# A change to a kernel

A Trainium2 kernel in raw Bass. Each change is traced through the code before it is run; then its result is given, and at the end why.

## The inputs

From the reference program:

~~~python
kernel_name = 'mk_seq_postln_d1_jaxref_r8_d94f27'
~~~

The reference program's inputs, by name, type and shape:

~~~text
L0_attn_hidden_states: float32 [1, 1024, 512]
L0_attn_in_proj_w: float32 [18560, 512]
L0_attn_conv_w: float32 [10240, 1, 4]
L0_attn_conv_b: float32 [10240]
L0_attn_dt_bias: float32 [128]
L0_attn_A_log: float32 [128]
L0_attn_D: float32 [128]
L0_attn_norm_w: float32 [8192]
L0_attn_out_proj_w: float32 [512, 8192]
L0_ffn_weight: float32 [512, 512]
L0_ffn_bias: float32 [512]
~~~

## The kernel

This version passes the check below. Parts that the changes do not touch are left out, as marked.

~~~python
from contextlib import ExitStack
import concourse.bass as bass
import concourse.mybir as mybir
import numpy as np
F32 = mybir.dt.float32
I32 = mybir.dt.int32
BF16 = mybir.dt.bfloat16
ALU = mybir.AluOpType
ACT = mybir.ActivationFunctionType
AX_X = mybir.AxisListType.X
P = 128
L, HID, NH, HD, G, NS, KC = 1024, 512, 128, 64, 8, 128, 4
DIN = NH * HD
NCH = L // P
KH = HID // P
UPG = DIN // G // P
HPG = NH // G
UNITS = G * UPG
HALF = L // 2
EPS = 1e-5
# ... lines 21 to 26 stand in the diff
        items.append("x")
    if v >= 5 or (v == 0 and not first):
        items.append("a")
    elif v and not first:
        items.append("o")
    items.append("z")
    if v in (2, 4) and not last:
        items.append("bc")
    if v == 0 and not first:
        items.append("var")
    if v == UPG - 1 and not last:
        items += ["cb", "bn"]
    return items
PROLOGUE_ITEMS = ["b", "c", "x", "cb", "bn"]
ITEMS_PER_GROUP = sum(len(bank_items(v, False, False)) for v in range(UPG))
BANK_BASE = (len(PROLOGUE_ITEMS) + sum(len(bank_items(v, True, False)) for v in range(UPG))
             - ITEMS_PER_GROUP)
EPILOGUE_ITEMS = ["a", "var"] + ["o"] * 4
def bank_count(g, v, item, first, last, nth=0):
    base = len(PROLOGUE_ITEMS) if first else ITEMS_PER_GROUP * g + BANK_BASE
    before = sum(len(bank_items(u, first, last)) for u in range(v))
    if v == UPG:
        return base + before + EPILOGUE_ITEMS.index(item) + nth + 1
    return base + before + bank_items(v, first, last).index(item) + 1
class Event:
    def __init__(self, sem, per=1, start=0):
        self.sem, self.per, self.start = sem, per, start
    def at(self, n, i=None):
        i = self.per if i is None else i + 1
        return self.per * (n - self.start) + i
def build(nc, a):
    with ExitStack() as ctx:
        def sb(name, shape, dt=F32):
            return ctx.enter_context(nc.sbuf_tensor(name, shape, dt))
        def psum(name, cols):
            return ctx.enter_context(nc.psum_tensor(name, [P, cols], F32))
        def sem(name):
            return ctx.enter_context(nc.semaphore(name))
# ... lines 65 to 67 left out
        acc = sb("acc", [P, NCH, HID])
        accg = sb("accg", [P, NCH, HID])
        raw = sb("raw", [P, 2 * HID])
        rawo = sb("rawo", [P, HID])
        ws = sb("ws", [P, 2, 2, 2, HID], BF16)
        wo = sb("wo", [P, 2, UPG, HID], BF16)
        ys = sb("ys", [P, 2, UPG, L], BF16)
        bcraw = sb("bcraw", [P, HID])
# ... lines 76 to 104 left out
        ones = sb("ones", [P, 1])
# ... lines 106 to 112 left out
        bank_full = [sem("bank0_full"), sem("bank1_full")]
        bank_free = [sem("bank0_free"), sem("bank1_free")]
        raw_in, rawo_in, par_in = sem("raw_in"), sem("rawo_in"), sem("par_in")
        bcraw_in, bcpar_in = sem("bcraw_in"), sem("bcpar_in")
        csg_in, hp_in, hpc_in = sem("csg_in"), sem("hp_in"), sem("hpc_in")
        w_hi = sem("w_hi")
        wsplit = event("wsplit", 1, -1)
# ... lines 120 to 135 left out
        states = event("states")
# ... lines 137 to 161 left out
        w_sets, wo_w, pars, bc_w, bc_pars = a["w_sets"], a["wo_w"], a["pars"], a["bc_w"], a["bc_pars"]
# ... lines 163 to 168 left out
        fw = ws[:].rearrange("p a b c n -> p (a b c n)").bitcast(F32).rearrange("p (o n) -> p o n", o=4)
        fbias = bcraw[:]
        fwx = xT[:].rearrange("p a t -> p (a t)").rearrange("p (o n) -> p o n", o=4)
        fres = [zT[:, 0:HID], zT[:, HID:]]
# ... lines 173 to 185 left out
        def fwt(s, k):
            part = ys[:, s // 2, 0:4].rearrange("p u t -> p (u t)")
            at = (s % 2) * 4 * HID + k * HID
            return part[:, at:at + HID]
        def fqt_bank(c):
            return pb[:, (c % 2) * 512:(c % 2) * 512 + 256].bitcast(BF16)
        def f_bank(c):
            return (pd[:, 0:HID], pd[:, HID:], pa[0][:], pa[1][:])[c % 4]
        stage = accg[:].rearrange("p c n -> p (c n)")
        T = [acc[:].rearrange("p c n -> p (c n)")[:, i * L:(i + 1) * L] for i in range(4)]
# ... lines 196 to 203 left out
        def over_chunks(t):
            return t.unsqueeze(1).broadcast_to([P, NCH, P])
# ... lines 206 to 215 left out
                for v in range(UPG):
                    step(g, v)
            for v in range(UPG):
                step(G - 1, v, last=True)
            after()
        block = ctx.enter_context(nc.Block())
        @block.sync
        def _(sp):
            def before():
                for i in range(2):
                    sp.dma_start(stage.rearrange("p (k t) -> p k t", k=KH)[:, 2 * i:2 * i + 2],
                                 a["hT"].rearrange("(k p) t -> p k t",
                                                   p=P)[:, 2 * i:2 * i + 2]).then_inc(hs_in[i], 16)
                    if i == 0:
                        sp.dma_start(raw[:, 0:HID], a["dt_w"]).then_inc(dtw_in, 16)
                for dst, src in ((dtb, a["dt_bias"].unsqueeze(0).broadcast_to([P, NH])),
                                 (alog, a["A_log"].unsqueeze(0).broadcast_to([P, NH])),
                                 (tri[:], a["tri"]), (e127, a["e127"]), (identf[:], a["identf"]),
                                 (identb[:], a["identb"]), (sel[:], a["sel"])):
                    sp.dma_start(dst, src).then_inc(cin, 16)
                load_bc(0, 0)
            def load_bc(g, i):
                if not (isinstance(g, int) and g == 0 and i == 0):
                    sp.wait_ge(bcw_split, 2 * g + i)
                sp.dma_start(bcraw[:], bc_w[2 * g + i]).then_inc(bcraw_in, 16)
                if i == 0:
                    if not (isinstance(g, int) and g == 0):
                        sp.wait_ge(bc_conv, 6 * g)
                    sp.dma_start(bcpar[:], bc_pars[g]).then_inc(bcpar_in, 16)
            def load_group(g):
                n = UPG * g - 1
                sp.wait_ge(pc_full.sem, pc_full.at(n))
                sp.dma_start(csg[:], cs_dram[g]).then_inc(csg_in, 16)
                sp.wait_ge(gl_lo.sem, gl_lo.at(n))
                sp.dma_start(hp[:, 0:3], hp_dram[g, :, 0:3]).then_inc(hp_in, 16)
                sp.wait_ge(scan.sem, scan.at(n))
                sp.dma_start(hp[:, 3], hp_dram[g, :, 3]).then_inc(hpc_in, 16)
            def step(g, v, prologue=False, first=False, last=False):
                n = UPG * g + v
                if prologue:
                    sp.wait_ge(s_dve, 3)
                    for k in range(3):
                        if k:
                            sp.wait_ge(wsplit.sem, k)
                        sp.dma_start(raw[:], w_sets[k]).then_inc(raw_in, 16)
                        if k < 2:
                            sp.dma_start(par[:, k], pars[k]).then_inc(par_in, 16)
                        if k == 1:
                            load_bc(0, 1)
                    sp.wait_ge(s_dve, SETUP_DVE_HP)
                    sp.wait_ge(s_act, SETUP_ACT)
                    for i in range(SPLITS):
                        sp.dma_start(csg[i * HPG:(i + 1) * HPG, :],
                                     csp[0:HPG, i, :]).then_inc(csg_in, 16)
                    sp.dma_start(hp[:, 0:3], hpx[:, 0, 0:3]).then_inc(hp_in, 16)
                    sp.dma_start(hp[:, 3], hpx[:, 0, 3]).then_inc(hpc_in, 16)
                    sp.dma_start(hp_dram.rearrange("g p k c h -> p g (k c h)"),
                                 hpx.rearrange("p g k c h -> p g (k c h)")).then_inc(s_hp, 16)
                    for i in range(SPLITS):
                        sp.dma_start(cs_dram[:, i * HPG:(i + 1) * HPG, :],
                                     csp[:, i, :]).then_inc(s_hp, 16)
                    return
                if v == 0 and not first:
                    load_group(g)
                if first and v == UPG - 1:
# ... lines 281 to 287 stand in the diff
                    sp.wait_ge(wo_lo.sem, wo_lo.at(n - 1))
                sp.dma_start(rawo[:], wo_w[n]).then_inc(rawo_in, 16)
                if not (last and v >= UPG - 2):
                    sp.wait_ge(conv.sem, conv.at(n, 0))
                    sp.dma_start(par[:, (v + 2) % 4], pars[n + 2]).then_inc(par_in, 16)
            def after():
                sp.wait_ge(bank_full[1], bank_count(G - 1, UPG - 1, "z", False, True))
                sp.dma_start(fw, a["ffn_w"].rearrange("(c p) n -> p c n", p=P)).then_inc(fw_in, 16)
                sp.dma_start(hid, a["hidden"].rearrange("(c p) n -> p c n", p=P)).then_inc(hid_in, 16)
                sp.dma_start(fbias,
                             a["ffn_bias"].unsqueeze(0).broadcast_to([P, HID])).then_inc(fbias_in, 16)
                for c in range(NCH):
                    sp.wait_ge(fo_ready, c + 1)
                    sp.dma_start(a["out"][c * P:(c + 1) * P, :], acc[:, c]).then_inc(f_out, 16)
                sp.wait_ge(f_out, 16 * NCH)
            walk(sp, step, before, after)
        @block.tensor
        def _(pe):
            def three(out, lhi, llo, rhi, rlo, start, stop):
                pe.matmul(out, lhi, rhi, start=start, stop=False)
                pe.matmul(out, lhi, rlo, start=False, stop=False)
                return pe.matmul(out, llo, rhi, start=False, stop=stop)
            def project(out, whi, wlo, half):
                for k in range(KH):
                    c, t = slice(k * P, (k + 1) * P), slice(half * HALF, (half + 1) * HALF)
                    last = three(out, whi[:, c], wlo[:, c], hs[:, 0, k, t], hs[:, 1, k, t],
                                 k == 0, k == KH - 1)
                return last
            def bank(b, count):
                if not (isinstance(count, int) and count == 1):
                    pe.wait_ge(bank_free[b], count - 1)
                return pa[b][:]
            def before():
                pe.wait_ge(s_pool, 3)
                pe.wait_ge(s_act, SETUP_ACT_W)
                pe.wait_ge(s_dve, 3)
                for c in range(NCH):
                    for k in range(KH):
                        t, h = slice(c * P, (c + 1) * P), slice(k * P, (k + 1) * P)
                        last = three(pb[:, t], hs[:, 0, k, t], hs[:, 1, k, t],
                                     ws[:, 0, 0, 0, h], ws[:, 0, 1, 0, h], k == 0, k == KH - 1)
                last.then_inc(s_pe, 1)
                for i, item in enumerate("bc"):
                    pe.wait_ge(bcw_split, i + 1)
                    for b in range(2):
                        project(bank(b, i + 1), bcw[:, 0], bcw[:, 1], b).then_inc(bank_full[b], 1)
                pe.wait_ge(wsplit.sem, wsplit.at(-1))
                for b in range(2):
                    project(bank(b, 3), ws[:, 1, 0, 0], ws[:, 1, 1, 0], b).then_inc(bank_full[b], 1)
                pe.wait_ge(s_dve, SETUP_DVE_ADT)
                for i in range(2):
                    last = pe.matmul(pc[i][:], tri[:], T[1][:, i * 512:(i + 1) * 512],
# ... lines 340 to 342 left out
                for c in range(NCH):
                    pe.transpose(pb[:, c * P:(c + 1) * P], T[2][:, c * P:(c + 1) * P], identf[:])
                for i in range(2):
                    last = pe.matmul(pd[:, i * 512:(i + 1) * 512], e127,
                                     T[2][:, i * 512:(i + 1) * 512], start=True, stop=True)
                last.then_inc(s_pe, 1)
            def cb_items(g, count_cb, count_bn):
                pe.wait_ge(bc_lo, 2 * g + 2)
                pe.wait_ge(bc_hi, 2 * g + 2)
                for b in range(2):
# ... lines 353 to 357 left out
                    last.then_inc(bank_full[b], 1)
                for b in range(2):
# ... lines 360 to 363 left out
                    last.then_inc(bank_full[b], 1)
            def step(g, v, prologue=False, first=False, last=False):
# ... lines 366 to 371 left out
                w = ws[:, v % 2]
                def broadcast(i):
# ... lines 374 to 381 left out
                    if i < 4:
                        which = sel[:, h, 0:1].broadcast_to([SELK, P])
# ... lines 384 to 401 left out
                def out_tile(b):
# ... lines 403 to 406 left out
                    if v in range(1, 5):
                        out_half(bank(b, count("o")), 2 * (v - 1) + b, 4).then_inc(bank_full[b], 1)
                    else:
                        out_half(bank(b, count("a")), 2 * ((v - 5) % UPG) + b,
                                 0).then_inc(bank_full[b], 1)
                def project_z(b):
                    project(bank(b, count("z")), w[:, 0, 1], w[:, 1, 1], b).then_inc(bank_full[b], 1)
# ... lines 414 to 417 left out
                pe.wait_ge(wsplit.sem, wsplit.at(n))
                for b in range(2):
                    if not (last and v == UPG - 1):
                        project(bank(b, count("x")), w[:, 0, 0], w[:, 1, 0], b).then_inc(bank_full[b], 1)
# ... lines 422 to 447 left out
                m.then_inc(states.sem, 1)
# ... lines 449 to 452 left out
                if v in (2, 4) and not last:
                    i = (2, 4).index(v)
                    pe.wait_ge(bcw_split, 2 * (g + 1) + i + 1)
                    for b in range(2):
                        project(bank(b, count("bc")), bcw[:, 0], bcw[:, 1], b).then_inc(bank_full[b], 1)
# ... lines 458 to 461 left out
            def out_half(out, tile, u0):
                t = slice(tile * P, (tile + 1) * P)
                for u in range(u0, u0 + 4):
                    m = three(out, ys[:, 0, u, t], ys[:, 1, u, t], wo[:, 0, u], wo[:, 1, u],
# ... lines 466 to 477 left out
            def variance(g, count):
                n = UPG * g
                pe.wait_ge(y_ssq.sem, y_ssq.at(n - 1))
                for b in range(2):
                    out = bank(b, count)
                    for c in range(4):
                        m = pe.matmul(out[:, c:c + 1], ssq[:, (4 * b + c) * P:(4 * b + c + 1) * P],
                                      ones[:], start=True, stop=True)
                    m.then_inc(bank_full[b], 1)
            def after():
                n = UNITS
# ... lines 489 to 491 left out
                for b in range(2):
                    out_half(bank(b, count("a")), NCH - 2 + b, 0).then_inc(bank_full[b], 1)
# ... lines 494 to 497 left out
                for tile in range(NCH):
                    b = tile % 2
                    out_half(bank(b, count("o", tile // 2)), tile, 4).then_inc(bank_full[b], 1)
# ... lines 501 to 522 left out
                        pe.wait_ge(acc_end, NCH)
                    if c >= 4:
                        pe.wait_ge(f_sum, c - 3)
                    for k in range(KH):
                        for s in range(SPLITS):
                            m = pe.matmul(f_bank(c), fqts[:, c % 4, k * P:(k + 1) * P], fwt(s, k),
                                          start=(k == 0 and s == 0), stop=(k == KH - 1 and s == 2))
                    m.then_inc(f_mm, 1)
                for c in range(NCH):
                    transpose_tokens(c)
                    if c:
                        linear(c - 1)
                linear(NCH - 1)
            walk(pe, step, before, after)
        @block.scalar
        def _(act):
            A = act.activation
            def before():
                for i in range(2):
                    act.wait_ge(hs_in[i], 16)
                    A(hs[:, 0, 2 * i:2 * i + 2].rearrange("p k t -> p (k t)"),
                      stage[:, 2 * i * L:(2 * i + 2) * L], ACT.Copy).then_inc(s_act, 1)
                act.wait_ge(dtw_in, 16)
                A(ws[:, 0, 0, 0], raw[:, 0:HID], ACT.Copy).then_inc(s_act, 1)
                bcw_take(0, 0)
                act.wait_ge(s_dve, SETUP_DVE_X)
                A(T[1], T[0], ACT.Abs).then_inc(s_act, 1)
                act.wait_ge(s_act, SETUP_ACT_ABS)
                A(T[1], T[1], ACT.Exp, scale=-1.0).then_inc(s_act, 1)
                act.wait_ge(cin, 16 * 7)
                A(alog, alog, ACT.Exp).then_inc(s_act, 1)
                act.wait_ge(s_pool, 2)
                set_hi(0, 1)
                act.wait_ge(bank_full[1], 1)
                bcw_take(0, 1)
                set_hi(1, 0)
                bc_take(0, 0, 1, None, True)
                bc_finish(0, 0, True)
                bc_take(0, 1, 2, None, False)
# ... lines 562 to 567 stand in the diff
                A(csp[:, 0], pb[:], ACT.Copy).then_inc(s_act, 1)
                A(by_group(3), chunk_group_head(pd[:]), ACT.Exp).then_inc(s_act, 1)
                act.wait_ge(s_dve, SETUP_DVE_DIFF)
                A(T[3], T[3], ACT.Exp).then_inc(s_act, 1)
                act.wait_ge(s_dve, SETUP_DVE_R1)
                A(csp[:, 1], res1, ACT.Copy).then_inc(s_act, 1)
                act.wait_ge(s_dve, SETUP_DVE_R2)
                A(csp[:, 2], res2, ACT.Copy).then_inc(s_act, 1)
            def set_hi(k, parity):
                act.wait_ge(raw_in, 16 * (k + 1))
                A(ws[:, parity, 0], raw[:].rearrange("p (a n) -> p a n", a=2),
                  ACT.Copy).then_inc(w_hi, 1)
            def bcw_take(g, i):
                act.wait_ge(bcraw_in, 16 * (2 * g + i + 1))
                A(bcw[:, 0], bcraw[:], ACT.Copy).then_inc(bcw_hi, 1)
            def bc_conv_in(b, i, count, g):
                act.wait_ge(bank_full[b], count)
                A(xpad[:, PAD + b * HALF:PAD + (b + 1) * HALF], pa[b][:], ACT.Copy)
                A(bcT[:, b * HALF:(b + 1) * HALF], pa[b][:], ACT.Identity,
                  bias=bcpar[:, i, KC:KC + 1], scale=bcpar[:, i, KC - 1:KC]).then_inc(bank_free[b], 1)
            def bc_take(g, i, count, n, first):
                if n is not None:
                    act.wait_ge(conv.sem, conv.at(n))
                act.wait_ge(bcpar_in, 16 * (g + 1))
                if not (first and i == 0):
                    act.wait_ge(bc_lo, 2 * g + i)
                for b in range(2):
                    bc_conv_in(b, i, count, g)
            def bc_finish(g, i, prologue=False):
                act.wait_ge(bc_conv, 3 * (2 * g + i + 1))
                A(bcT[:], bcT[:], ACT.Silu).then_inc(bc_silu, 1)
                act.wait_ge(bc_silu, 2 * g + i + 1)
                A((bT, cnext)[i][:, 0], bcT[:], ACT.Copy).then_inc(bc_hi, 1)
            def x_take(k, vk, count, b):
                if b == 0:
                    act.wait_ge(par_in, 16 * (k + 1))
                act.wait_ge(bank_full[b], count)
                A(xpad[:, PAD + b * HALF:PAD + (b + 1) * HALF], pa[b][:], ACT.Copy)
                A(xT[:, vk % 2, b * HALF:(b + 1) * HALF], pa[b][:], ACT.Identity,
                  bias=par[:, vk % 4, KC:KC + 1],
                  scale=par[:, vk % 4, KC - 1:KC]).then_inc(bank_free[b], 1)
            def wo_high(m, vm):
                act.wait_ge(rawo_in, 16 * (m + 1))
                A(wo[:, 0, vm], rawo[:], ACT.Identity, scale=par[:, vm % 4, 6:7]).then_inc(wo_hi.sem, 1)
            def keep_half(b, tile, count):
                act.wait_ge(bank_full[b], count)
                A(accg[:, tile], pa[b][:], ACT.Copy).then_inc(bank_free[b], 1)
            def bn_take(count):
                for b in range(2):
                    act.wait_ge(bank_full[b], count)
# ... lines 618 to 623 left out
            def spread(g, count):
                for b in range(2):
                    act.wait_ge(bank_full[b], count)
                    A(sd[:, 4 * b:4 * b + 4], pa[b][:, 0:4], ACT.Sqrt, bias=eps[:],
                      scale=1.0 / (DIN // G)).then_inc(bank_free[b], 1)
            def step(g, v, prologue=False, first=False, last=False):
# ... lines 630 to 649 left out
                    act.wait_ge(glm.sem, glm.at(n, i))
                    if not (first and v == 0):
                        act.wait_ge(ydiag.sem, ydiag.at(n - 1, i))
                    A(gl[:, i, 0], ex[:, i % 2], ACT.Copy).then_inc(gl_hi.sem, 1)
                x_next = not (last and v == UPG - 1)
                keep = v >= 5 or (v == 0 and not first)
                keep_tile = 2 * ((v - 5) % UPG)
                if v == 0:
                    act.wait_ge(hp_in, 16 * (g + 1))
                decay(0)
                if x_next:
                    act.wait_ge(conv.sem, conv.at(n - 1))
                    if v in (3, 5) and not last:
                        act.wait_ge(bc_conv, 3 * (2 * (g + 1) + (3, 5).index(v) + 1))
                    if not (first and v == 0):
                        act.wait_ge(y_diag.sem, y_diag.at(n - 1))
                    x_take(n + 1, v + 1, count("x"), 0)
                decay(1)
                matrix_hi(0)
                matrix_hi(1)
                if x_next:
                    x_take(n + 1, v + 1, count("x"), 1)
                if v in (2, 4) and not last:
                    act.wait_ge(ct_ready, g + 1)
                    bcw_take(g + 1, (2, 4).index(v))
                decay(2)
                decay(3)
                if keep:
                    keep_half(0, keep_tile, count("a"))
                if first and v == 1:
                    act.wait_ge(s_hp, 16 * (1 + SPLITS))
                if not (first and v == 0):
                    gate_parts(n - 1, (v - 1) % UPG)
                if keep:
                    keep_half(1, keep_tile + 1, count("a"))
                matrix_hi(2)
                matrix_hi(3)
                for b in range(2):
# ... lines 688 to 693 stand in the diff
                    act.wait_ge(conv.sem, conv.at(n))
                    A(xT[:, (v + 1) % 2], xT[:, (v + 1) % 2], ACT.Silu).then_inc(x_ready.sem, 1)
                if not (first and v == 0):
                    act.wait_ge(y_ssq.sem, y_ssq.at(n - 1))
                for b in range(2):
                    act.wait_ge(pc_full.sem, pc_full.at(n, 4 + b))
                    A(eb[:, b * HALF:(b + 1) * HALF], pc[b][:], ACT.Exp).then_inc(ebd.sem, 1)
                act.wait_ge(scan.sem, scan.at(n))
                if not (first and v == 0):
                    act.wait_ge(yoff.sem, yoff.at(n - 1))
                A(sts[:, 0, 1:].rearrange("p c n -> p (c n)"),
                  st[:, 1:].rearrange("p c n -> p (c n)"), ACT.Copy).then_inc(st_hi.sem, 1)
                if v in (2, 4) and not last:
                    bc_take(g + 1, (2, 4).index(v), count("bc"), n, False)
                if v == 0 and not first:
                    spread(g, count("var"))
                if v == UPG - 1 and not last:
                    bn_take(count("bn"))
            def after():
                n = UNITS
                def count(item, nth=0):
                    return bank_count(G - 1, UPG, item, False, True, nth)
                for b in range(2):
                    keep_half(b, NCH - 2 + b, count("a"))
                gate_parts(n - 1, UPG - 1)
                spread(G, count("var"))
                def roots(i, h, stat, done):
                    act.wait_ge(stat, 4 * (h + 1))
                    A(half(root[i], h), means(i, h)[:, :, 1], ACT.Sqrt, bias=eps[:]).then_inc(done, 1)
                def normed(i, h, out, ready, done):
                    act.wait_ge(ready, h + 1)
                    for c in range(4 * h, 4 * h + 4):
                        A(out[:, c], acc[:, c], ACT.Identity, bias=column(nmr[i], c),
                          scale=column(rs[i], c)).then_inc(done, 1)
                def scaled(h):
                    act.wait_ge(fx_scale, h + 1)
                    for c in range(4 * h, 4 * h + 4):
                        A(hid[:, c], accg[:, c], ACT.Copy, scale=column(finv, c)).then_inc(fx_scaled, 1)
                def part(s, k):
                    src, ready, done = ((pc[k % 2][:], fw_tr, fw_p0), (fres[k % 2], fw_r1, fw_p1),
                                        (fres[k % 2], fw_r2, fw_p2))[s]
                    act.wait_ge(ready, k + 1)
                    A(fwt(s, k), src, ACT.Copy).then_inc(done, 1)
# ... lines 737 to 756 left out
        def _(dve):
# ... lines 758 to 762 left out
            def before():
# ... lines 764 to 772 left out
                chain(dve.tensor_tensor(ws[:, 0, 1, 0], raw[:, 0:HID], ws[:, 0, 0, 0], ALU.subtract))
                dve.wait_ge(s_pe, 1)
                dve.wait_ge(cin, 16 * 7)
                chain(dve.tensor_tensor(chunks(T[0]), chunks(pb[:]), over_chunks(dtb), ALU.add))
                assert made[0] == SETUP_DVE_X
                dve.wait_ge(s_act, SETUP_ACT_A)
                chain(dve.tensor_scalar(T[2], T[1], 2.0, None, ALU.add))
                chain(dve.reciprocal(T[2], T[2]))
                chain(dve.tensor_tensor(T[2], T[2], T[1], ALU.mult))
                chain(dve.tensor_tensor(T[3], T[2], T[2], ALU.mult))
                chain(dve.tensor_scalar(T[1], T[3], 1.0 / 19, None, ALU.mult))
                for d in (17, 15, 13, 11, 9, 7, 5, 3):
                    if d == 11:
                        bc_conv_of(0, 0, 1)
                    chain(dve.scalar_tensor_tensor(T[1], T[1], 1.0 / d, T[3], ALU.add, ALU.mult))
                chain(dve.scalar_tensor_tensor(T[1], T[1], 1.0, T[2], ALU.add, ALU.mult))
                chain(dve.tensor_scalar(T[0], T[0], 0.0, None, ALU.max))
                chain(dve.scalar_tensor_tensor(T[0], T[1], 2.0, T[0], ALU.mult, ALU.add))
                chain(dve.scalar_tensor_tensor(chunks(T[1]), chunks(T[0]), -1.0, over_chunks(alog),
                                               ALU.mult, ALU.mult))
# ... lines 793 to 795 left out
                chain(dve.tensor_copy(T[2][:, 0:512], pc[0][:]))
                chain(dve.tensor_copy(T[2][:, 512:], pc[1][:]))
# ... lines 798 to 801 left out
                chain(dve.tensor_tensor(T[3], pd[:], T[2], ALU.subtract))
# ... lines 803 to 808 left out
                chain(dve.tensor_copy(by_group(0), chunk_group_head(T[0])))
                chain(dve.tensor_tensor(by_group(1), chunk_group_head(T[0]), chunk_group_head(T[3]),
                                        ALU.mult))
                chain(dve.tensor_copy(by_group(2), chunk_group_head(T[2])))
                assert made[0] == SETUP_DVE_HP
            def conv_taps(dst, taps, ev_sem, base, between=()):
                for j in range(PAD):
                    i = PAD - 1 - j
                    dve.scalar_tensor_tensor(dst, xpad[:, i:i + L], taps[:, i:i + 1], dst, ALU.mult,
# ... lines 818 to 831 left out
            def cb_take(g, count):
                for b in range(2):
                    dve.wait_ge(bank_full[b], count)
                    m = dve.tensor_tensor(cbm[:, 4 * b:4 * b + 4],
                                          pa[b][:].rearrange("p (c n) -> p c n", c=4),
                                          tri[:].unsqueeze(1).broadcast_to([P, 4, P]), ALU.mult)
# ... lines 838 to 843 left out
            def gate_diag(m, vm):
# ... lines 845 to 848 left out
                dve.scalar_tensor_tensor(yt[:], xT[:, vm % 2], par[:, vm % 4, 5:6], pd[:], ALU.mult,
                                         ALU.add).then_inc(y_diag.sem, 1)
            def wo_low(m, vm):
                dve.wait_ge(wo_hi.sem, wo_hi.at(m))
                dve.scalar_tensor_tensor(wo[:, 1, vm], rawo[:], par[:, vm % 4, 6:7],
                                         wo[:, 0, vm], ALU.mult, ALU.subtract).then_inc(wo_lo.sem, 1)
            def decay_off(m):
                dve.wait_ge(yoff.sem, yoff.at(m))
                dve.wait_ge(ebd.sem, ebd.at(m))
                dve.tensor_tensor(eb[:, P:], pb[:, P:], eb[:, P:], ALU.mult).then_inc(y_off.sem, 1)
# ... lines 859 to 862 left out
            def gate(m, z_count):
# ... lines 864 to 866 left out
                dve.tensor_tensor(yt[:], yt[:], zT[:], ALU.mult).then_inc(y_gate.sem, 1)
            def join_halves(tile, b, count):
                dve.wait_ge(bank_full[b], count)
                dve.tensor_tensor(accg[:, tile], accg[:, tile], pa[b][:], ALU.add).then_inc(bank_free[b], 1)
            def add_out(tile, b, count):
                join_halves(tile, b, count)
                dve.wait_ge(bank_free[b], count)
                dve.scalar_tensor_tensor(acc[:, tile], accg[:, tile], rstd[:, tile:tile + 1],
                                         acc[:, tile], ALU.mult, ALU.add).then_inc(acc_end, 1)
# ... lines 876 to 880 left out
            def step(g, v, prologue=False, first=False, last=False):
# ... lines 882 to 891 left out
                def times(kind, dst, ev, used):
                    if started:
                        dve.wait_ge(used.sem, used.at(n - 1))
                    dve.tensor_tensor(dst[:].rearrange("p (c h d) -> p c h d", c=NCH, h=2),
                                      pb[:].rearrange("p (c h d) -> p c h d", c=NCH, h=2),
                                      hp[:, kind, :, 2 * v:2 * v + 2].unsqueeze(3)
                                      .broadcast_to([P, NCH, 2, HD]), ALU.mult).then_inc(ev.sem, 1)
                def times_hi(part, src, ready, hi, used):
# ... lines 900 to 902 left out
                    dve.tensor_copy(part[:, 0].rearrange("p c n -> p (c n)"), src[:]).then_inc(hi.sem, 1)
                def matrix(i):
                    dve.wait_ge(expd.sem, expd.at(n, i))
                    dve.tensor_tensor(ex[:, i % 2], ex[:, i % 2],
                                      cbm[:, 4 * (i % 2):4 * (i % 2) + 4].rearrange("p c n -> p (c n)"),
                                      ALU.mult).then_inc(glm.sem, 1)
# ... lines 909 to 914 left out
                if v == 0:
                    for b in range(2):
                        dve.wait_ge(bank_free[b], len(PROLOGUE_ITEMS) - 1 if first else
# ... lines 918 to 936 left out
                times_hi(xd, xdf, xd_f, xd_hi, states)
# ... lines 938 to 945 left out
                def scan_start():
                    if v == 0:
                        dve.wait_ge(hpc_in, 16 * (g + 1))
                    dve.wait_ge(states.sem, states.at(n))
# ... lines 950 to 952 left out
                def scan_next(c):
                    dve.wait_ge(scan.sem, scan.at(n, c - 1))
                    for h in range(2):
                        r = slice(h * HD, (h + 1) * HD)
                        m = dve.scalar_tensor_tensor(
                            st[:, c + 1, r], st[:, c, r], hp[:, 3, c, 2 * v + h:2 * v + h + 1],
                            pb[:, c * P + h * HD:c * P + (h + 1) * HD], ALU.mult, ALU.add)
# ... lines 960 to 975 left out
            def after():
                n = UNITS
# ... lines 978 to 985 left out
                E, N = xdf[:, 0:HID], xdf[:, HID:]
                def to_grid(out, src, done):
                    magic = 1.5 * 2.0 ** 22
                    link(dve.tensor_scalar(E.bitcast(I32), src.bitcast(I32), 0x7F800000, None,
                                           ALU.bitwise_and))
                    link(dve.tensor_scalar(E, E, 1.0, None, ALU.max))
                    link(dve.scalar_tensor_tensor(N, E, -2.0 ** -23, src, ALU.mult, ALU.add))
                    link(dve.scalar_tensor_tensor(N, E, magic, N, ALU.mult, ALU.add))
                    dve.scalar_tensor_tensor(out, E, magic, N, ALU.mult, ALU.subtract).then_inc(done, 1)
                def scales(amax, top, scale, inv, neg):
                    link(dve.tensor_scalar(scale, amax, top, 1.0 / 6.0, ALU.min, ALU.mult))
                    link(dve.tensor_scalar(neg, scale, -1.0, None, ALU.mult))
# ... lines 998 to 1006 left out
                def norm_scales(i, h, rooted, done):
                    dve.wait_ge(rooted, h + 1)
                    link(dve.reciprocal(half(rs[i], h), half(root[i], h)))
                    dve.scalar_tensor_tensor(half(nmr[i], h), means(i, h)[:, :, 0], -1.0,
                                             half(rs[i], h), ALU.mult, ALU.mult).then_inc(done, 1)
# ... lines 1012 to 1033 left out
                def token_sum(c):
                    dve.wait_ge(f_mm, c + 1)
                    dve.wait_ge(fx_bias, c + 1)
                    dve.scalar_tensor_tensor(acc[:, c], f_bank(c), column(fneg, c), accg[:, c],
                                             ALU.mult, ALU.add).then_inc(f_sum, 1)
# ... lines 1039 to 1043 left out
                scales(wmax, 3.0e38, wscale, winv, wneg).then_inc(fw_scale, 1)
                rstd_take(G, bank_count(G - 1, UPG, "var", False, True))
                for tile in range(NCH):
                    add_out(tile, tile % 2, bank_count(G - 1, UPG, "o", False, True, tile // 2))
                    if tile < 4:
                        dve.wait_ge(fw_scaled, tile + 1)
                        if tile:
                            dve.wait_ge(fw_grid, tile)
                        to_grid(fwx[:, tile], fwx[:, tile], fw_grid)
                    if tile:
                        stat1(tile - 1)
                    if tile == 4:
                        norm_scales(0, 0, n1_root, n1_ready)
                    if tile == 6:
                        token_scales(0)
                stat1(NCH - 1)
                norm_scales(0, 1, n1_root, n1_ready)
                token_grid(0)
                token_grid(1)
                token_scales(1)
                rest1(0)
                rest1(1)
                token_grid(2)
                rest1(2)
                rest1(3)
                token_grid(3)
                for c in range(4):
                    token_grid(4 + c)
                    token_sum(c)
                token_sum(4)
                token_sum(5)
                norm_scales(1, 0, n2_root, n2_ready)
                token_sum(6)
                token_sum(7)
                norm_scales(1, 1, n2_root, n2_ready)
            walk(dve, step, before, after)
        @block.gpsimd
        def _(pool):
            def before():
# ... lines 1083 to 1089 stand in the diff
                    pool.tensor_tensor(ws[:, parity, 0], src, ones[:].unsqueeze(2)
                                       .broadcast_to([P, 2, HID]), ALU.mult).then_inc(w_hi, 1)
                pool.wait_ge(w_hi, k + 1)
                pool.tensor_tensor(ws[:, parity, 1], src, ws[:, parity, 0],
                                   ALU.subtract).then_inc(wsplit.sem, 1)
            def split_bc(g, i):
                pool.wait_ge(bcw_hi, 2 * g + i + 1)
                pool.tensor_tensor(bcw[:, 1], bcraw[:], bcw[:, 0], ALU.subtract).then_inc(bcw_split, 1)
            def bc_low(g, i):
                pool.wait_ge(bc_hi, 2 * g + i + 1)
                pool.tensor_tensor((bT, cnext)[i][:, 1], bcT[:], (bT, cnext)[i][:, 0],
                                   ALU.subtract).then_inc(bc_lo, 1)
            def add_out(g, tile, b, count):
                if tile == 0:
                    pool.wait_ge(rstd_ready, g)
                pool.wait_ge(bank_free[b], count)
                pool.tensor_tensor(accg[:, tile], accg[:, tile],
                                   rstd[:, tile:tile + 1].broadcast_to([P, HID]),
                                   ALU.mult).then_inc(acc_scaled, 1)
                pool.wait_ge(acc_scaled, NCH * (g - 1) + tile + 1)
                pool.tensor_tensor(acc[:, tile], acc[:, tile], accg[:, tile],
                                   ALU.add).then_inc(acc_sum, 1)
            def add_off(m):
                pool.wait_ge(y_off.sem, y_off.at(m))
                pool.wait_ge(y_diag.sem, y_diag.at(m))
                pool.tensor_tensor(yt[:, P:], yt[:, P:], eb[:, P:], ALU.add).then_inc(y_sum.sem, 1)
            def gate_low(m, vm):
                pool.wait_ge(y_hi.sem, y_hi.at(m))
                pool.tensor_tensor(ys[:, 1, vm], yt[:], ys[:, 0, vm], ALU.subtract).then_inc(y_lo.sem, 1)
            def gate_sum(m, vm):
                pool.wait_ge(y_sq.sem, y_sq.at(m))
                if vm == 0:
                    pool.tensor_tensor(ssq[:], eb[:], ones[:].broadcast_to([P, L]),
                                       ALU.mult).then_inc(y_ssq.sem, 1)
                else:
                    pool.wait_ge(y_ssq.sem, y_ssq.at(m - 1))
                    pool.tensor_tensor(ssq[:], ssq[:], eb[:], ALU.add).then_inc(y_ssq.sem, 1)
            def step(g, v, prologue=False, first=False, last=False):
# ... lines 1128 to 1148 stand in the diff
                    pool.wait_ge(hi.sem, hi.at(n))
                    pool.tensor_tensor(part[:, 1].rearrange("p c n -> p (c n)"), f[:],
                                       part[:, 0].rearrange("p c n -> p (c n)"),
                                       ALU.subtract).then_inc(lo.sem, 1)
                    if f is xdf and not (first and v == 0):
                        gate_low(n - 1, (v - 1) % UPG)
                if not (first and v == 0):
                    gate_sum(n - 1, (v - 1) % UPG)
                if v in (3, 5) and not last:
                    bc_low(g + 1, (3, 5).index(v))
# ... lines 1159 to 1164 stand in the diff
                gate_sum(UNITS - 1, UPG - 1)
                def by_scale(out, w, column, done):
                    pool.tensor_tensor(out.rearrange("p (q i) -> p q i", i=P),
                                       w.rearrange("p (q i) -> p q i", i=P),
                                       column.unsqueeze(2).broadcast_to([P, 4, P]),
                                       ALU.mult).then_inc(done, 1)
                pool.wait_ge(fw_scale, 1)
                for o in range(4):
                    by_scale(fwx[:, o], fw[:, o], winv[:, 4 * o:4 * o + 4], fw_scaled)
                pool.wait_ge(hid_in, 16)
                for c in range(NCH):
                    pool.wait_ge(acc_end, c + 1)
                    pool.tensor_tensor(acc[:, c], acc[:, c], hid[:, c], ALU.add).then_inc(res_sum, 1)
                    if c < 4:
                        pool.wait_ge(fw_grid, c + 1)
                        by_scale(fw[:, c], fwx[:, c], wneg[:, 4 * c:4 * c + 4], fw_quant)
                pool.wait_ge(fbias_in, 16)
                for k in range(KH):
                    pool.wait_ge(fw_p1, k + 1)
                    pool.tensor_tensor(fres[k % 2], fres[k % 2], fwt(1, k),
                                       ALU.subtract).then_inc(fw_r2, 1)
                    for c in (2 * k, 2 * k + 1):
                        pool.wait_ge(fx_scaled, c + 1)
                        pool.tensor_tensor(accg[:, c], accg[:, c], fbias, ALU.add).then_inc(fx_bias, 1)
            walk(pool, step, before, after)
def kernel(L0_attn_hidden_states, L0_attn_in_proj_w, L0_attn_conv_w, L0_attn_conv_b, L0_attn_dt_bias,
           L0_attn_A_log, L0_attn_D, L0_attn_norm_w, L0_attn_out_proj_w, L0_ffn_weight, L0_ffn_bias):
    import concourse.bacc as bacc
    from concourse.bass_utils import run_bass_kernel_spmd
    import ml_dtypes
    f32 = np.float32
    hidden = np.asarray(L0_attn_hidden_states)[0]
    w = np.asarray(L0_attn_in_proj_w)
# ... lines 1198 to 1204 stand in the diff
    taps = np.concatenate([np.asarray(L0_attn_conv_w)[:, 0, :],
                           np.asarray(L0_attn_conv_b)[:, None]], axis=1).reshape(-1, P, KC + 1)
    pars = np.zeros((UNITS, P, 8), f32)
    pars[:, :, 0:KC + 1] = taps[:UNITS]
    pars[:, :, 5] = np.repeat(np.asarray(L0_attn_D), HD).reshape(UNITS, P)
    pars[:, :, 6] = np.asarray(L0_attn_norm_w).reshape(UNITS, P)
    bc_pars = np.stack([taps[UNITS:UNITS + G], taps[UNITS + G:]], axis=2)
    e127 = np.zeros((P, P), f32)
    e127[P - 1] = 1.0
# ... lines 1214 to 1220 stand in the diff
        "identf": np.eye(P, dtype=f32), "identb": np.eye(P).astype(ml_dtypes.bfloat16),
        "tri": np.triu(np.ones((P, P), f32)), "e127": e127, "sel": sel,
    }
    ins = {k: np.ascontiguousarray(x) for k, x in ins.items()}
    nc = bacc.Bacc("TRN2", target_bir_lowering=False, num_devices=1)
    aps = {k: nc.dram_tensor("in_" + k, x.shape, mybir.dt.from_np(x.dtype), kind="ExternalInput").ap()
           for k, x in ins.items()}
    aps["out"] = nc.dram_tensor("out", (L, HID), F32, kind="ExternalOutput").ap()
    aps["hp_dram"] = nc.dram_tensor("hp_dram", (G, P, 4, NCH, HPG), F32, kind="Internal").ap()
    aps["cs_dram"] = nc.dram_tensor("cs_dram", (G, SELK, L), BF16, kind="Internal").ap()
    build(nc, aps)
    r = run_bass_kernel_spmd(nc, [{"in_" + k: x for k, x in ins.items()}], core_ids=[0])
    return r.results[0]["out"].reshape(1, L, HID)
~~~

## The check

Each version is built for the chip and then run in the instruction-level simulator with its race detector on. The run must end, and the outputs must be finite and agree with the reference within bounds. A version can fail by a data race, a semaphore race, a deadlock, NaN or inf, wrong values, a read of memory that it has not written, or a refusal by the build. The simulator fills memory that was never written with NaN and refuses most reads of bytes that still belong to an earlier tile.

## Change 1, to the kernel above

~~~diff
--- before.py
+++ after.py
@@ -21,6 +21,7 @@
 PAD = KC - 1
 SPLITS = 3
 SELK = SPLITS * HPG
+HI_BY_POOL = (3, 5, 7)
 def bank_items(v, first, last):
     items = []
     if not (last and v == UPG - 1):
@@ -281,7 +282,7 @@
                     sp.wait_ge(s_hp, 16 * (1 + SPLITS))
                 if v in (0, 3) and not last:
                     load_bc(g + 1, (0, 3).index(v))
-                if not (last and v == UPG - 1):
+                if not (last and v >= UPG - 2):
                     sp.wait_ge(wsplit.sem, wsplit.at(n + 1))
                     sp.dma_start(raw[:], w_sets[n + 3]).then_inc(raw_in, 16)
                 if not (first and v == 0):
@@ -562,6 +563,7 @@
                 bc_finish(0, 1, True)
                 x_take(0, 0, 3, 0)
                 x_take(0, 0, 3, 1)
+                set_hi(2, 1)
                 act.wait_ge(conv.sem, conv.at(-1))
                 A(xT[:, 0], xT[:, 0], ACT.Silu).then_inc(x_ready.sem, 1)
                 act.wait_ge(s_pe, 3)
@@ -688,6 +690,8 @@
                     act.wait_ge(bank_full[b], count("z"))
                     A(zT[:, b * HALF:(b + 1) * HALF], pa[b][:], ACT.Silu).then_inc(bank_free[b], 1)
                 wo_high(n, v)
+                if v not in HI_BY_POOL and not (last and v >= UPG - 2):
+                    set_hi(n + 3, v % 2)
                 if v in (3, 5) and not last:
                     bc_finish(g + 1, (3, 5).index(v))
                 if x_next:
@@ -1083,7 +1087,7 @@
                 pool.memset(xpad[:, 0:PAD], 0.0).then_inc(s_pool, 1)
                 pool.memset(eps[:], EPS).then_inc(s_pool, 1)
                 pool.memset(ones[:], 1.0).then_inc(s_pool, 1)
-            def split_set(k, parity, hi_too=True):
+            def split_set(k, parity, hi_too=False):
                 src = raw[:].rearrange("p (a n) -> p a n", a=2)
                 if hi_too:
                     pool.wait_ge(raw_in, 16 * (k + 1))
@@ -1128,21 +1132,18 @@
                 n = UPG * g + v
                 if prologue:
                     split_bc(0, 0)
-                    split_set(0, 1, False)
+                    split_set(0, 1)
                     split_bc(0, 1)
-                    split_set(1, 0, False)
+                    split_set(1, 0)
                     bc_low(0, 0)
                     bc_low(0, 1)
+                    split_set(2, 1)
                     pool.wait_ge(s_dve, SETUP_DVE_HP)
                     pool.wait_ge(s_act, SETUP_ACT)
                     pool.memset(acc[:], 0.0).then_inc(s_pool, 1)
                     return
                 if not (first and v == 0):
                     add_off(n - 1)
-                if not (last and v == UPG - 1):
-                    if first and v == 0:
-                        pool.wait_ge(bank_full[1], len(PROLOGUE_ITEMS))
-                    split_set(n + 2, (v + 1) % 2)
                 if v in (2, 4) and not last:
                     split_bc(g + 1, (2, 4).index(v))
                 for part, f, hi, lo in ((xd, xdf, xd_hi, xd_lo), (xs, xsf, xs_hi, xs_lo)):
@@ -1159,6 +1160,10 @@
                 if v in range(1, 5) and not first:
                     for b in range(2):
                         add_out(g, 2 * (v - 1) + b, b, bank_count(g, v, "o", first, last))
+                if not (last and v >= UPG - 2):
+                    if v in HI_BY_POOL:
+                        pool.wait_ge(states.sem, states.at(n))
+                    split_set(n + 3, v % 2, v in HI_BY_POOL)
             def after():
                 add_off(UNITS - 1)
                 gate_low(UNITS - 1, UPG - 1)
@@ -1198,7 +1203,7 @@
     tiles = w.reshape(-1, P, KH, P).transpose(0, 3, 2, 1).reshape(-1, P, HID)
     z_t, x_t, b_t, c_t = 0, UNITS, 2 * UNITS, 2 * UNITS + G
     wo = np.ascontiguousarray(np.asarray(L0_attn_out_proj_w).T).reshape(UNITS, P, HID)
-    sets = np.zeros((UNITS + 2, P, 2, HID), f32)
+    sets = np.zeros((UNITS + 1, P, 2, HID), f32)
     sets[:UNITS, :, 0] = tiles[x_t:x_t + UNITS]
     sets[1:UNITS + 1, :, 1] = tiles[z_t:z_t + UNITS]
     bc_w = np.stack([tiles[b_t:b_t + G], tiles[c_t:c_t + G]], axis=1).reshape(2 * G, P, HID)
@@ -1214,7 +1219,7 @@
     sel = np.repeat(np.tile(np.eye(HPG, dtype=f32), (SPLITS, 1))[:, :, None], HD,
                     axis=2).astype(ml_dtypes.bfloat16)
     ins = {
-        "hT": hidden.T, "hidden": hidden, "w_sets": sets.reshape(UNITS + 2, P, 2 * HID), "wo_w": wo,
+        "hT": hidden.T, "hidden": hidden, "w_sets": sets.reshape(UNITS + 1, P, 2 * HID), "wo_w": wo,
         "bc_w": bc_w, "pars": pars, "bc_pars": bc_pars, "dt_w": tiles[-1],
         "dt_bias": np.asarray(L0_attn_dt_bias), "A_log": np.asarray(L0_attn_A_log),
         "ffn_w": np.asarray(L0_ffn_weight), "ffn_bias": np.asarray(L0_ffn_bias),
~~~

### Trace

Step 1. The diff, in order.
- `HI_BY_POOL = (3, 5, 7)` is new.
- Sync: the load of `w_sets[n + 3]` into `raw` now stops at v = 5 of the last group. It touches `raw`, `raw_in` and `wsplit`.
- Scalar prologue: adds `set_hi(2, 1)` (`raw`, `ws[:, 1, 0]`, `w_hi`).
- Scalar step: adds `set_hi(n + 3, v % 2)` after `wo_high` for v in 0, 1, 2, 4, 6.
- GpSimd: the default becomes `hi_too=False`, so the prologue calls lose their explicit False.
- GpSimd prologue: adds `split_set(2, 1)`.
- GpSimd step: the early `split_set(n + 2, (v + 1) % 2)` and its first-step `bank_full[1]` wait go. A late `split_set(n + 3, v % 2, ...)` comes in, with a `states` wait for v = 3, 5, 7.
- Host: `sets` shrinks from UNITS + 2 to UNITS + 1, in the allocation and in the reshape.

Step 2. Constants. UPG = 8192/8/128 = 8 and UNITS = 64. `wsplit` is `event("wsplit", 1, -1)`, so `at(n)` = (n + 1) + 1 = n + 2. Set k is the (k + 1)th increment, so step n of the PE needs sets 0..n + 1. Set n + 1 holds x of unit n + 1 and z of unit n, which is what step n projects from `ws[:, v % 2]`.

Step 3. Parity. Set 0 goes to 1, set 1 to 0, set 2 to 1. Set n + 3 has parity (n + 4) % 2 = v % 2. Step n + 2 reads `ws[:, (v + 2) % 2]`, the same half, and needs set n + 3. The buffer is therefore right, but it is the half that step n itself reads. The rewrite must follow the x and z projections of step n.

Step 4. Last trips. Sync loads up to n = 61, giving set 64. The host holds indices 0..64. The split also ends at n = 61. PE step 63 waits for `wsplit.at(63)` = 65, which is exactly sets 0..64. At n = 62 and 63 neither Scalar nor GpSimd waits for raw data, since both carry `last and v >= UPG - 2`. The counts agree.

Step 5. Prologue. Sync loads set 2 after `wsplit` reaches 2. Scalar runs `x_take(0, 0, 3, 0)` and `x_take(0, 0, 3, 1)`, which wait for both banks to be full with item 3, the projections from `ws[:, 1, ...]`. Then `set_hi(2, 1)` waits for `raw_in` 48 and overwrites `ws[:, 1, 0]`. Does the low part also follow the PE? GpSimd waits for `w_hi` 3, incremented after those bank waits. That ordering replaces the removed `pool.wait_ge(bank_full[1], len(PROLOGUE_ITEMS))`.

Step 6. Could the prologue wait in a circle? GpSimd order is split 0, split 1, `bc_low` twice, split 2. `bc_low(0, 1)` needs `bc_finish(0, 1)`, which Scalar runs before `x_take`. Raw set 2 needs split 1, whose high part Scalar gave before `bc_take`. PE item 3 needs `wsplit` 1 and bank_free 2, both earlier. No edge points forward.

Step 7. The steady chain for `raw`. At step n Sync waits for `wsplit.at(n + 1)` = n + 3, so sets 0..n + 2 are split, and then loads set n + 3. At n = 0 it waits for 3, given by the prologue's split 2. At n = 10 (v = 2) it waits for 13, given by GpSimd at the end of step 9, and loads set 13; Scalar waits for `raw_in` 16*14. The split reads `raw` only after `w_hi`, so both readers have finished when `wsplit` rises, and the next DMA cannot overtake them.

Step 8. `w_hi` has two incrementers. Can Scalar's set k + 1 stand in for GpSimd's set k? At v = 3 GpSimd makes set n + 3; at v = 4 Scalar makes set n + 4, but it first waits for raw n + 4, which loads only after `wsplit` for n + 3. The reverse handover, v = 2 to v = 3, goes through the same load, as does v = 7 to v = 0. Each increment is ordered behind the preceding wait, so the count is unambiguous.

Step 9. Scalar rewrite of the half in use. `set_hi(n + 3, v % 2)` comes after both waits `act.wait_ge(bank_full[b], count("z"))`. Those increments are on the z matmuls, and x was issued before them. The Trainium skill's TensorE page states that MATMULs start and complete in program order, so both projections have finished reading. GpSimd's low part follows through `w_hi`.

Step 10. GpSimd rewrite at v = 3, 5, 7. `states.at(n)` guards `ws[:, v % 2, 0]` and its low part. Is z of step n issued before `m.then_inc(states.sem, 1)`? The x calls are printed ahead of it. The calls of `project_z` are in the left-out lines 422 to 447, or else in 449 to 452. Printed hints favour before: Scalar takes z before it waits for the scan, which DVE starts only after `states.wait`, and item order puts z ahead of "bc", which follows the increment. These hints do not prove it. The deciding lines are left out.

Step 11. Deadlock in the steady state. Scalar at step n waits for raw n + 3, hence for the end of GpSimd step n - 1. That tail needs `bc_hi` from Scalar step n - 1, bank_free of "o" of step n - 1, and `states(n - 1)`. The PE x projection of step n already needs those "o" banks freed, and Scalar took that x before reaching `set_hi`. GpSimd at the end of step n needs `w_hi` from Scalar step n, or `states(n)`, whose low operand `xd` it wrote earlier in the same step. At v = 0 Sync's `load_group` waits only on events of the previous unit before it loads raw. No cycle appears.

Step 12. Waits lost with the removed block. Apart from `raw_in` and `w_hi`, only the first-step `bank_full[1]` >= 5 went. GpSimd's next first-group writes include `xd`/`xs` low parts behind DVE's high parts, `bcw[:, 1]` behind `bcw_hi`, and `ys` low parts behind `y_hi`; each of these has its own printed wait. `memset(acc)` came before that wait in the passing order too and keeps its two setup waits.

Step 13. The final reuse of `ws` as `fw`. Sync waits for the last z on bank 1. The PE reached it after `wsplit` 65, so every writer of `ws` precedes it, and in-order matmuls cover bank 0. Operands are legal: Scalar copies SBUF fp32 to SBUF bf16 over [P, 2, HID], the same call as sets 0 and 1; GpSimd touches no PSUM.

Step 14. Weighing. Counts, parities, the two-source semaphore and the tail all close. The riskiest access is GpSimd's write of `ws[:, 1, 0]` at v = 3, 5, 7, guarded by `pool.wait_ge(states.sem, states.at(n))`. It is sound if z is issued before the states matmuls, as printed hints suggest. Should it fail, it would be a data race with z's weight reads. The forecast is a pass.

Verdict before the run: it passes the check (chance of passing: 77 in 100).

### Result

The version passed the check.

## Why change 1 passed

A near version deadlocked:

~~~text
DeadlockException: Deadlock detected!
simulate(): machine quiescent with 6 timeline(s) still parked — deadlock:
  The program has branches, so an instruction said to be still to come may never run.
  Core 0: PE is stuck at I-5692 (EventSemaphore, just before kernel.py:386): wsplit (Sem113) is 64 and must be >= 65. Everything found on this core that adds to it has run; PL I-11685 (TensorTensor, kernel.py:1092) is the last in program order.
  Core 0: SP is stuck at I-449 (DMACopy, kernel.py:295): bank1_full (Sem101) is 224 and must be >= 226. PE I-5758 (Matmult, kernel.py:309) would add 1, but comes 59 instructions after I-5692, where PE is stuck; 7 more instructions would add to it.
[cut]
~~~

From that version to this one (the hunks that bear on the fault; 3 others are left out):

~~~diff
--- before.py
+++ after.py
@@ -282,4 +283,7 @@
                 if v in (0, 3) and not last:
                     load_bc(g + 1, (0, 3).index(v))
+                if not (last and v >= UPG - 2):
+                    sp.wait_ge(wsplit.sem, wsplit.at(n + 1))
+                    sp.dma_start(raw[:], w_sets[n + 3]).then_inc(raw_in, 16)
                 if not (first and v == 0):
                     sp.wait_ge(wo_lo.sem, wo_lo.at(n - 1))
@@ -288,7 +292,4 @@
                     sp.wait_ge(conv.sem, conv.at(n, 0))
                     sp.dma_start(par[:, (v + 2) % 4], pars[n + 2]).then_inc(par_in, 16)
-                if not (last and v >= UPG - 4):
-                    sp.wait_ge(wsplit.sem, wsplit.at(n + 2))
-                    sp.dma_start(raw[:], w_sets[n + 4]).then_inc(raw_in, 16)
             def after():
                 sp.wait_ge(bank_full[1], bank_count(G - 1, UPG - 1, "z", False, True))
@@ -690,5 +691,5 @@
                     A(zT[:, b * HALF:(b + 1) * HALF], pa[b][:], ACT.Silu).then_inc(bank_free[b], 1)
                 wo_high(n, v)
-                if not (last and v >= UPG - 3):
+                if v not in HI_BY_POOL and not (last and v >= UPG - 2):
                     set_hi(n + 3, v % 2)
                 if v in (3, 5) and not last:
@@ -1156,6 +1161,8 @@
                     for b in range(2):
                         add_out(g, 2 * (v - 1) + b, b, bank_count(g, v, "o", first, last))
-                if not (last and v >= UPG - 3):
-                    split_set(n + 3, v % 2)
+                if not (last and v >= UPG - 2):
+                    if v in HI_BY_POOL:
+                        pool.wait_ge(states.sem, states.at(n))
+                    split_set(n + 3, v % 2, v in HI_BY_POOL)
             def after():
                 add_off(UNITS - 1)
~~~

The easiest place to break is the tail. In the last group, step 63 still projects z of unit 63 from set 64, and the PE waits for `wsplit.at(63)` = 63 + 1 + 1 = 65. The new bound `not (last and v >= UPG - 2)` stands on Sync's load, Scalar's `set_hi` and GpSimd's `split_set`. It lets v = 5 run, so n = 61 handles set 61 + 3 = 64, and sets 0 to 64 give 65 increments.

The near version bounded `set_hi` and `split_set` with `v >= UPG - 3`, which ends at n = 60 and set 63. Its load, `w_sets[n + 4]` under `v >= UPG - 4`, also ended at 59 + 4 = 63. Set 64 was neither loaded nor split. The message says exactly this: "wsplit (Sem113) is 64 and must be >= 65", and everything that adds to it has run. SP, stuck on `bank1_full`, merely follows, since the PE matmul that would add 1 comes after the stuck wait.

The rule is in the code: the final `wait_ge` must not ask for more than the number of splits issued.

The overwrite of the `ws` half still in use is held on Scalar by the waits on `count("z")`. On GpSimd it is held by `states.at(n)`. The z calls that this needs ahead of the states matmuls are not printed; the clean race-detector run supports that order.

On a chip. No chip run of this version is shown, and a pass in the simulator leaves that open.

The trace in hindsight. Step 4 decided it: it counted the last trip as set 64 and the PE's need as 65, the very increment that the near version lacked. Recounted, n = 10 waits for 13 and loads set 13, and set 64 lands in parity 1, the half that step 63 reads. Step 10 rested on left-out lines, namely where `project_z` is called, and said so. The pass settles that doubt for the simulated run. Step 11's claim that no cycle appears also rested partly on unprinted waits, and the run, which ended, settles it.

To carry over. When a prefetch distance or the engine that feeds a stage changes, recount at the last trips the highest set loaded, converted and split against the consumer's final wait. Then check that each new writer of a half still in use waits for that half's last reader.
